# A change to a kernel

A Trainium2 kernel in raw Bass. Each change is traced through the code before it is run; then its result is given, and at the end why.

## The inputs

From the reference program:

~~~python
kernel_name = 'mk_gnn_preln_d2_gnn_r64_dba9a5'
~~~

The reference program's inputs, by name, type and shape:

~~~text
x: float32 [100000, 16]
src: int32 [50000]
dst: int32 [50000]
edge_attr_16: float32 [50000, 16]
edge_attr_8: float32 [50000, 8]
L0_gnn_W1: float32 [8, 64]
L0_gnn_b1: float32 [64]
L0_gnn_W2: float32 [64, 256]
L0_gnn_b2: float32 [256]
L0_gnn_root: float32 [16, 16]
L0_gnn_bias: float32 [16]
L0_gnn_ln_w: float32 [16]
L0_gnn_ln_b: float32 [16]
L1_gnn_W_msg: float32 [16, 256]
L1_gnn_b_msg: float32 [256]
L1_gnn_W_attn: float32 [16, 256]
L1_gnn_b_attn: float32 [256]
~~~

## The kernel

This version passes the check below. Parts that the changes do not touch are left out, as marked.

~~~python
from contextlib import ExitStack
import concourse.bass as bass
from concourse import mybir
F32 = mybir.dt.float32
I32 = mybir.dt.int32
BF16 = mybir.dt.bfloat16
ALU = mybir.AluOpType
ACT = mybir.ActivationFunctionType
X = mybir.AxisListType.X
N = 100000
E = 50000
C = 16
P = 125
T = E // P
CT = 8
CE = CT * P
NCH = T // CT
NP = N // P
NS = NP // NCH
W = C * C
HID = 64
K8 = 8
ENDS = 2 * T
EP = 100
EG = ENDS // EP
SPLITC = E // 8 // (NCH // 2)
NB = 10
NN = NP // NB
EPS = 1e-5
SKIP = float(1 << 20)
BIG = 3.0e38
LINKS1 = 52
STEPS = NCH * 4
class Chain:
    def __init__(self, sem):
        self.sem, self.count, self.loop = sem, 0, None
    def next(self):
        self.count += 1
        if self.loop is None:
            return self.count
        i, first, per = self.loop
        return i * per + (self.count - first * per)
    def enter(self, i, first, per):
        self.loop = (i, first, per)
        self.start = self.count
    def leave(self, times):
        per = self.loop[2]
        assert self.count - self.start == per, (self.count, self.start, per)
        self.count = self.start + times * per
        self.loop = None
def gnn_kernel(nc, x, src_cols, dst, dst_cols, ends, end_cols, ea16T, ea8T, W1, b1, W2, b2, root, bias, ln_w, ln_b,
               Wm, bm, Wa, ba, ident, fold, out, part=2):
    agg_tab = nc.dram_tensor("agg_tab", [N, C + 1], F32, kind="Internal").ap()
    ft_tab = nc.dram_tensor("ft_tab", [N, C], F32, kind="Internal").ap()
    x1_tab = nc.dram_tensor("x1_tab", [N, C], F32, kind="Internal").ap()
    stack_tab = nc.dram_tensor("stack_tab", [6 * C, E], BF16, kind="Internal").ap()
    flag_tab = nc.dram_tensor("flag_tab", [E], F32, kind="Internal").ap()
    row_tab = nc.dram_tensor("row_tab", [4, T, 2, W], F32, kind="Internal").ap()
    with ExitStack() as ctx:
        def sb(name, shape, dt=F32):
            return ctx.enter_context(nc.sbuf_tensor(name, shape, dt))
        def sem(name):
            return ctx.enter_context(nc.semaphore(name))
        def sem2(name):
            return [sem(f"{name}_even"), sem(f"{name}_odd")]
        hb = sb("hb", [P, NP * C])
# ... lines 67 to 81 left out
        col_i = sb("col_i", [P, NCH, CT], I32)
# ... lines 83 to 86 left out
        ARENA = 27400
        arena = sb("arena", [128, ARENA])
        place = [0]
        def carve(rows, cols, dt=F32):
            words = cols if dt != BF16 else cols // 2
            a = arena[0:rows, place[0]:place[0] + words]
            place[0] += words
            assert place[0] <= ARENA, place[0]
            return a if dt == F32 else a.bitcast(dt)
        rr = carve(P, NP * C)
        base = place[0]
        xin = [carve(P, (CT + NS) * C).rearrange("p (t c) -> p t c", c=C) for _ in range(2)]
# ... lines 99 to 101 left out
        src0 = [carve(P, CT, I32) for _ in range(2)]
        ea8 = [carve(K8, CE) for _ in range(2)]
        dstb = [carve(P, CE, I32) for _ in range(2)]
        hid = [carve(HID + 1, CE) for _ in range(2)]
        S0 = [carve(P, CT * P).rearrange("p (t e) -> p t e", t=CT) for _ in range(2)]
# ... lines 107 to 109 left out
        sc0 = [carve(P, CT, I32) for _ in range(2)]
        dc0 = carve(P, CT)
        hT = carve(128, 2 * P).rearrange("p (g e) -> p g e", g=2)
        spx = carve(128, SPLITC)
# ... lines 114 to 116 left out
        top0 = place[0]
        place[0] = 0
# ... lines 119 to 127 left out
        e_n = carve(EP, EG, I32)
        e_1 = carve(EP, EG)
        e_2 = carve(EP, EG)
        zero = carve(P, 17 * 400)
        assert place[0] <= base
        place[0] = base
        ag = [carve(P, NN * (C + 1)).rearrange("p (n c) -> p n c", n=NN) for _ in range(2)]
        xn = [carve(P, NN * C).rearrange("p (n c) -> p n c", n=NN) for _ in range(2)]
        nt = carve(P, NN * C).rearrange("p (n c) -> p n c", n=NN)
# ... lines 137 to 140 left out
        place[0] = 0
        src1 = [carve(P, CT, I32) for _ in range(2)]
# ... lines 143 to 150 left out
        sc1 = [carve(P, CT, I32) for _ in range(2)]
# ... lines 152 to 156 left out
        MT = [carve(P, 2 * W).rearrange("p (t w) -> p t w", t=2) for _ in range(2)]
# ... lines 158 to 166 left out
        top1, place[0] = place[0] - 2 * CT * C, base1
# ... lines 168 to 173 left out
        place[0] = base1
        bm_m, bm_x, bm_c, bm_w, bm_a = (carve(128, 2 * ENDS).rearrange("p (h e) -> p h e", h=2) for _ in range(5))
        assert place[0] <= base1 + 4 * EG * W
        place[0] = base1
        fin = [carve(P, NN * C) for _ in range(3)]
        bank = [ctx.enter_context(nc.psum_tensor(f"bank{i}", [128, 512], F32)) for i in range(8)]
        s_const = sem("s_const")
        s_dload = sem("s_dload")
        s_zero = sem("s_zero")
        s_zeroed = sem("s_zeroed")
        s_flag = sem("s_flag")
        s_flagst = sem("s_flagst")
        s_root0 = sem("s_root0")
        s_ones = sem("s_ones")
# ... lines 188 to 193 left out
        l0_in = sem2("l0_in")
# ... lines 195 to 203 left out
        l0_rootc = sem("l0_rootc")
        l0_msg = sem("l0_msg")
        l0_seg = sem("l0_seg")
        l0_segc = sem("l0_segc")
        l0_put = sem2("l0_put")
        l0_gate = sem("l0_gate")
        sp_in = sem("sp_in")
        sp_done = sem("sp_done")
        sp_out = sem("sp_out")
        l0_run = sem("l0_run")
# ... lines 214 to 223 left out
        l1_in = sem2("l1_in")
        l1_got = sem2("l1_got")
        l1_gate = sem("l1_gate")
        l1_sp = sem("l1_sp")
        l1_ones = sem("l1_ones")
        l1_pre = sem("l1_pre")
# ... lines 230 to 240 left out
        l1_R = sem("l1_R")
        l1_w = sem("l1_w")
        l1_F = sem("l1_F")
        l1_S = sem("l1_S")
        l1_L = sem("l1_L")
        l1_ac = sem("l1_ac")
        l1_rowd = sem2("l1_rowd")
        l1_rowl = sem2("l1_rowl")
        l1_rowa = sem2("l1_rowa")
# ... lines 250 to 253 left out
        l1_Fc = sem("l1_Fc")
        l1_put = sem2("l1_put")
# ... lines 256 to 264 left out
        def wait_pos(eng, s, value):
            if not (isinstance(value, int) and value <= 0):
                eng.wait_ge(s, value)
        def valid(i, k):
            return not isinstance(i, int) or 0 <= 8 * i + k < STEPS
        def run_slots(eng, slot, chain=None, links=0):
            turns = STEPS // 8
            for k in range(8):
                slot(0, k)
            with eng.Fori(1, turns - 1) as i:
                if chain:
                    chain.enter(i, 1, links)
                for k in range(8):
                    slot(i, k)
            if chain:
                chain.leave(turns - 2)
            for k in range(8):
                slot(turns - 1, k)
            for k in range(5):
                slot(turns, k)
        def both(a):
            return a.rearrange("p (t w) -> p t w", t=2)
        block = ctx.enter_context(nc.Block())
        def bcast_rows(ap, rows, cols):
            return ap.rearrange("(a n) -> a n", a=1).broadcast_to([rows, cols])
        x_part = x.rearrange("(p n) c -> p (n c)", p=P)
        @block.sync
        def _(sp):
            for dst_ap, src_ap in (
                (d_i, dst_cols), (d_first, bcast_rows(dst_cols[0, :], P, T)),
                (d_last, bcast_rows(dst_cols[P - 1, :], P, T)), (dn, dst.rearrange("(p n) -> p n", p=100)),
                (e_b, bcast_rows(ends[0:ENDS], 128, ENDS)), (e_c, end_cols[0:EP, :]),
                (e_n, end_cols[EP:2 * EP, :]),
            ):
                sp.dma_start(dst_ap, src_ap).then_inc(s_dload, 16)
            sp.wait_ge(s_pad, 1)
            sp.dma_start(d_next[0:P - 1, :], dst_cols[1:P, :]).then_inc(s_dload, 16)
            for dst_ap, src_ap in (
                (ident_sb[:, :], ident), (fold_sb[:, :], fold), (w1_sb[:, :], W1),
# ... lines 304 to 312 left out
            for n in range(8):
                sp.dma_start(root_sb[n * C:(n + 1) * C, n * C:(n + 1) * C], root).then_inc(s_const, 16)
                sp.dma_start(bias_row[0:1, n * C:(n + 1) * C], bias.rearrange("(a n) -> a n", a=1)).then_inc(s_const, 16)
            def load(i, b):
                c = 2 * i + b
                if not (isinstance(i, int) and i == 0):
                    sp.wait_ge(l0_msg, c - 1)
                    sp.wait_ge(l0_seg, c - 1)
                sp.dma_start(src0[b], src_cols[:, bass.ds(c * CT, CT)]).then_inc(l0_in[b], 16)
                sp.dma_start(ea8[b], ea8T[:, bass.ds(c * CE, CE)]).then_inc(l0_in[b], 16)
                sp.dma_start(dstb[b], bcast_rows(dst[bass.ds(c * CE, CE)], P, CE)).then_inc(l0_in[b], 16)
                sp.dma_start(xin[b][:, CT:, :].rearrange("p t c -> p (t c)"),
                             x_part[:, bass.ds(c * NS * C, NS * C)]).then_inc(l0_in[b], 16)
                if b == 1:
                    if not (isinstance(i, int) and i == 0):
                        sp.wait_ge(sp_done, i)
                    sp.dma_start(spx, ea16T.rearrange("c (b n) -> (c b) n", b=8)[:, bass.ds(i * SPLITC, SPLITC)]
                                 ).then_inc(sp_in, 16)
            load(0, 0)
            load(0, 1)
            with sp.Fori(1, NCH // 2) as i:
                load(i, 0)
                load(i, 1)
            sp.wait_ge(l0_put[0], 128 * (NCH // 2))
            sp.wait_ge(l0_put[1], 128 * (NCH // 2))
            sp.wait_ge(l0_end, 16 * EG)
            sp.wait_ge(l0_rootc, NCH)
            sp.wait_ge(sp_out, 96 * (NCH // 2))
            for k in range(NB):
                if k >= 2:
# ... lines 343 to 352 left out
            def load1(i, k):
                c, b = 2 * i + k // 4, (k % 8) // 4
                wait_pos(sp, l1_A, 8 * (c - 1))
                sp.sem_inc(l1_sp, 1)
                wait_pos(sp, l1_M, 4 * (c - 1))
                sp.sem_inc(l1_sp, 1)
                sp.dma_start(src1[b], src_cols[:, bass.ds(c * CT, CT)]).then_inc(l1_in[b], 16)
                sp.dma_start(stk[b][0:6 * C, :], stack_tab[:, bass.ds(c * CE, CE)]).then_inc(l1_in[b], 16)
                sp.dma_start(flg[b], bcast_rows(flag_tab[bass.ds(c * CE, CE)], 128, CE)).then_inc(l1_in[b], 16)
                sp.dma_start(dsb[b], bcast_rows(dst[bass.ds(c * CE, CE)], P, CE)).then_inc(l1_in[b], 16)
            def rows_of(m, i, k):
                return row_tab[m, bass.ds(16 * i + 2 * k, 2), :, :].rearrange("t q w -> q t w")
            def slot(i, k):
                if k % 4 == 1 and valid(i, k + 3):
                    load1(i, k + 3)
                if valid(i, k - 3):
                    n, q = 8 * i + k - 3, (k - 3) % 2
                    sp.wait_ge(l1_d, n + 1)
                    sp.sem_inc(l1_sp, 1)
                    sp.dma_start(rows_of(0, i, k - 3), En[(k - 3) % 8][0:P:P - 1, :, 1, :]).then_inc(l1_rowd[q], 16)
                    sp.dma_start(rows_of(1, i, k - 3), dd[q][0:P:P - 1, :, :]).then_inc(l1_rowd[q], 16)
                if valid(i, k - 4):
                    n, q = 8 * i + k - 4, k % 2
                    sp.wait_ge(l1_ln, n + 1)
                    sp.sem_inc(l1_sp, 1)
                    sp.dma_start(rows_of(2, i, k - 4), lnd[q][0:P:P - 1, :, :]).then_inc(l1_rowl[q], 16)
                if valid(i, k - 5):
                    n, q = 8 * i + k - 5, (k - 5) % 2
                    sp.wait_ge(l1_ac, n + 1)
                    sp.sem_inc(l1_sp, 1)
                    sp.dma_start(rows_of(3, i, k - 5), both(arow[q])).then_inc(l1_rowa[q], 16)
            load1(0, 0)
            run_slots(sp, slot)
            for q in range(2):
                sp.wait_ge(l1_rowd[q], 16 * STEPS)
# ... lines 388 to 390 left out
            for m in range(4):
                sp.dma_start(rows4[m], row_tab[m, :, :, :].rearrange("t q w -> (t q) w")
                             .rearrange("(g p) w -> p g w", p=EP)).then_inc(b_in, 16)
            sp.wait_ge(l1_put[0], 128 * (NCH // 2))
            sp.wait_ge(l1_put[1], 128 * (NCH // 2))
            sp.wait_ge(b_put, 16 * EG)
            for k in range(NB + 2):
# ... lines 398 to 410 left out
        def _(pool):
            pool.memset(root_sb[:, :], 0.0).then_inc(s_root0, 1)
            pool.memset(zero, 0.0).then_inc(s_zero, 1)
            def gather(i, b):
                pool.wait_ge(l0_in[b], 64 * (i + 1))
                pool.sem_inc(l0_gate, 1)
                for t in range(CT):
                    pool.indirect_dma_start(out=xin[b][:, t, :], out_offset=None, in_=x,
                                            in_offset=bass.IndirectOffsetOnAxis(ap=src0[b][:, t:t + 1], axis=0)
                                            ).then_inc(l0_got[b], 16)
            def scatter(i, b):
                pool.wait_ge(l0_segc, 2 * i + b + 1)
                pool.sem_inc(l0_gate, 1)
                for t in range(CT):
                    pool.indirect_dma_start(out=agg_tab, out_offset=bass.IndirectOffsetOnAxis(ap=sc0[b][:, t:t + 1], axis=0),
                                            in_=segs[b][:, t, :], in_offset=None,
                                            bounds_check=N - 1, oob_is_err=False).then_inc(l0_put[b], 16)
            gather(0, 0)
            gather(0, 1)
            pool.wait_ge(s_zeroed, 64)
            with pool.Fori(1, NCH // 2) as i:
                scatter(i - 1, 0)
                gather(i, 0)
                scatter(i - 1, 1)
                gather(i, 1)
            scatter(NCH // 2 - 1, 0)
            scatter(NCH // 2 - 1, 1)
            pool.wait_ge(l0_runc, 1)
            for g in range(EG):
                pool.indirect_dma_start(out=agg_tab, out_offset=bass.IndirectOffsetOnAxis(ap=idx_e[:, g:g + 1], axis=0),
                                        in_=end_seg[:, g, :], in_offset=None,
                                        bounds_check=N - 1, oob_is_err=False).then_inc(l0_end, 16)
            for k in range(NB):
                pool.wait_ge(n_silu, k + 1)
                pool.wait_ge(n_in[k % 2], 32 * (k // 2 + 1))
                pool.tensor_tensor(hb[:, k * NN * C:(k + 1) * NN * C], ns[0].rearrange("p n c -> p (n c)"),
                                   xn[k % 2].rearrange("p n c -> p (n c)"), ALU.add).then_inc(n_x1, 1)
            if part == 1:
                return
            pool.wait_ge(n_out, 16 * NB)
            def gather1(i, b):
                c = 2 * i + b
                pool.wait_ge(l1_in[b], 64 * (i + 1))
                if not (isinstance(i, int) and i == 0):
                    pool.wait_ge(l1_pre, c - 1)
                pool.sem_inc(l1_gate, 1)
                for t in range(CT):
                    pool.indirect_dma_start(out=rows1[b][:, t, :], out_offset=None, in_=x1_tab,
                                            in_offset=bass.IndirectOffsetOnAxis(ap=src1[b][:, t:t + 1], axis=0)
                                            ).then_inc(l1_got[b], 16)
            def scatter1(i, b):
                pool.wait_ge(l1_Fc, 2 * i + b + 1)
                pool.sem_inc(l1_gate, 1)
                for t in range(CT):
                    pool.indirect_dma_start(out=ft_tab, out_offset=bass.IndirectOffsetOnAxis(ap=sc1[b][:, t:t + 1], axis=0),
                                            in_=fts[b][:, t, :], in_offset=None,
                                            bounds_check=N - 1, oob_is_err=False).then_inc(l1_put[b], 16)
            gather1(0, 0)
            gather1(0, 1)
            with pool.Fori(1, NCH // 2) as i:
                scatter1(i - 1, 0)
                gather1(i, 0)
                scatter1(i - 1, 1)
                gather1(i, 1)
            scatter1(NCH // 2 - 1, 0)
            scatter1(NCH // 2 - 1, 1)
            pool.wait_ge(b_fc, 1)
            for g in range(EG):
                pool.indirect_dma_start(out=ft_tab, out_offset=bass.IndirectOffsetOnAxis(ap=idx_e[:, g:g + 1], axis=0),
# ... lines 480 to 482 left out
        def _(pe):
            pe.wait_ge(s_const, 16 * 28)
            pe.wait_ge(s_ones, 1)
            def weights(i, b, s):
                c = 2 * i + b
                if not (isinstance(i, int) and i == 0 and b == 0 and s < 2):
                    pe.wait_ge(l0_prod, 4 * c + s - 1)
                for k in range(2):
                    t = 2 * s + k
                    ins = pe.matmul(bank[s % 2][0:P, k * W:(k + 1) * W], hid[b][:, t * P:(t + 1) * P], w2_sb[:, :],
                                    start=True, stop=True)
                ins.then_inc(l0_w, 1)
            def chunk(i, b):
                c = 2 * i + b
                pe.wait_ge(l0_in[b], 64 * (i + 1))
                if not (isinstance(i, int) and i == 0 and b == 0):
                    pe.wait_ge(l0_h, c)
                for k in range(2):
                    ins = pe.matmul(bank[2 + k][0:HID, 0:CE // 2], w1_sb[:, :], ea8[b][:, k * CE // 2:(k + 1) * CE // 2],
                                    start=True, stop=True)
                ins.then_inc(l0_z, 1)
                pe.wait_ge(l0_h, c + 1)
                weights(i, b, 0)
                weights(i, b, 1)
                pe.wait_ge(l0_hx, c + 1)
                if not (isinstance(i, int) and i == 0 and b == 0):
                    pe.wait_ge(l0_htc, c)
                for g in range(2):
                    ins = pe.transpose(bank[4][:, g * 128:g * 128 + P],
                                       hx[:, CT + 8 * g:CT + 8 * g + 8, :].rearrange("p t c -> p (t c)"),
                                       ident_sb[0:P, 0:P])
                ins.then_inc(l0_ht, 1)
                weights(i, b, 2)
                weights(i, b, 3)
                pe.wait_ge(l0_htc, c + 1)
                if not (isinstance(i, int) and i == 0 and b == 0):
                    pe.wait_ge(l0_rootc, c)
                for g in range(2):
                    pe.matmul(bank[5][0:P, g * 128:(g + 1) * 128], hT[:, g, :], root_sb[:, :], start=True, stop=False)
                    ins = pe.matmul(bank[5][0:P, g * 128:(g + 1) * 128], ones_row[:, :], bias_row[:, :],
                                    start=False, stop=True)
                ins.then_inc(l0_root, 1)
                pe.wait_ge(l0_msg, c + 1)
                if not (isinstance(i, int) and i == 0 and b == 0):
                    pe.wait_ge(l0_segc, c)
                for t in range(CT):
                    pe.matmul(bank[6][0:P, t * (C + 1):(t + 1) * (C + 1)], S0[b][:, t, :], msg[b][:, t, :],
                              start=True, stop=True)
                    ins = pe.matmul(bank[7][0:C + 1, 2 * t:2 * t + 2], msg[b][:, t, :], S0[b][:, t, 0:P:P - 1],
                                    start=True, stop=True)
                ins.then_inc(l0_seg, 1)
            chunk(0, 0)
            chunk(0, 1)
# ... lines 536 to 548 left out
            def edge_weights(i, k):
                b, s = (k % 8) // 4, k % 4
                n = 8 * i + k
                if s == 0:
                    if isinstance(i, int):
                        pe.wait_ge(l1_in[b], 64 * (n // 8 + 1))
                    else:
                        pe.wait_ge(l1_in[b], 64 * (i + k // 8 + 1))
                for t in range(2):
                    wait_pos(pe, l1_e, 2 * n + t - 1)
                    pe.matmul(bank[t][0:P, :], stk[b][:, (2 * s + t) * P:(2 * s + t + 1) * P], wstack[:, :],
                              start=True, stop=True).then_inc(l1_A, 1)
            def slot(i, k):
                if valid(i, k):
                    edge_weights(i, k)
                if valid(i, k - 4):
                    n, q, b, s = 8 * i + k - 4, k % 2, ((k - 4) % 8) // 4, k % 4
                    pe.wait_ge(l1_ex, n + 1)
                    wait_pos(pe, l1_ln, n)
                    for t in range(2):
                        ins = pe.matmul(bank[5][0:P, t * W:(t + 1) * W], Sm[b][:, 2 * s + t, :], ex[q][:, t, :],
                                        start=True, stop=True)
                    ins.then_inc(l1_D, 1)
                if valid(i, k - 1):
                    n = 8 * i + k - 1
                    pe.wait_ge(l1_e, 2 * n + 2)
                    wait_pos(pe, l1_M, n)
                    for t in range(2):
                        for h in range(2):
                            ins = pe.transpose(bank[2][:, (2 * h + t) * P:(2 * h + t + 1) * P],
                                               En[(k - 1) % 8][:, t, 1, h * 128:(h + 1) * 128], ident_sb[0:P, 0:P])
                    ins.then_inc(l1_T, 1)
                if valid(i, k - 2):
                    n, q = 8 * i + k - 2, k % 2
                    pe.wait_ge(l1_M, n + 1)
                    wait_pos(pe, l1_MTc, n)
                    for t in range(2):
                        for h in range(2):
                            ins = pe.transpose(bank[3][0:P, (2 * t + h) * 128:(2 * t + h + 1) * 128],
                                               Mx[q][:, h, t * P:(t + 1) * P], ident_sb[:, :])
                    ins.then_inc(l1_MT, 1)
                if valid(i, k - 5):
                    n, q, b, s = 8 * i + k - 5, (k - 5) % 2, ((k - 5) % 8) // 4, (k - 5) % 4
                    pe.wait_ge(l1_w, n + 1)
                    wait_pos(pe, l1_ac, n)
                    if s == 0:
                        wait_pos(pe, l1_Fc, 2 * i + (k - 5) // 4)
                    for t in range(2):
                        tt = 2 * s + t
                        pe.matmul(bank[6][0:P, b * 128 + tt * C:b * 128 + (tt + 1) * C], Sm[b][:, tt, :], vr[q][:, t, :],
                                  start=True, stop=True)
                        ins = pe.matmul(bank[7][0:2, t * W:(t + 1) * W], Sm[b][:, tt, 0:P:P - 1], wv[q][:, t, :],
                                        start=True, stop=True)
                    ins.then_inc(l1_F, 1)
                if valid(i, k - 2):
                    n, q, b, s = 8 * i + k - 2, k % 2, ((k - 2) % 8) // 4, (k - 2) % 4
                    pe.wait_ge(l1_MTc, n + 1)
                    wait_pos(pe, l1_d, n)
                    if s == 0:
                        pe.wait_ge(l1_L, 2 * i + (k - 2) // 4 + 1)
                    for t in range(2):
                        ins = pe.matmul(bank[4][0:P, t * W:(t + 1) * W], Lm[b][:, 2 * s + t, :], MT[q][:, t, :],
                                        start=True, stop=True)
                    ins.then_inc(l1_B, 1)
            run_slots(pe, slot)
            pe.wait_ge(b_row, 2)
            pe.wait_ge(l1_Fc, NCH)
            for j in range(12):
                m, h, r = j // 4, j // 2 % 2, j % 2
# ... lines 618 to 628 left out
            ins.then_inc(b_f, 1)
        @block.scalar
        def _(act):
            act.wait_ge(s_zero, 1)
            for tab, w in ((agg_tab, C + 1), (ft_tab, C)):
                flat = tab.rearrange("(p n) c -> p (n c)", p=P)
                for k in range(2):
                    half = NP * w // 2
                    act.dma_start(flat[:, k * half:(k + 1) * half], zero[:, 0:half]).then_inc(s_zeroed, 16)
            act.wait_ge(s_flag, 1)
            act.dma_start(flag_tab.rearrange("(p n) -> p n", p=100), dq).then_inc(s_flagst, 16)
            act.wait_ge(s_wsplit, 1)
# ... lines 641 to 643 left out
                act.dma_start(wstack[6 * C + k:6 * C + k + 1, :], wpart[C:C + 1, k, :]).then_inc(s_wstack, 16)
            act.wait_ge(s_const, 16 * 28)
            act.wait_ge(s_cols, 1)
            act.wait_ge(s_zeroed, 64)
            act.wait_ge(s_flagst, 16)
            def chunk(i, b):
                c = 2 * i + b
                act.wait_ge(l0_z, c + 1)
                if not (isinstance(i, int) and i == 0):
                    act.wait_ge(l0_w, 4 * (c - 1))
                z = [bank[2 + k][0:HID, 0:CE // 2] for k in range(2)]
                for k in range(2):
                    ins = nc.scalar.activation(hid[b][0:HID, k * CE // 2:(k + 1) * CE // 2], z[k], ACT.Silu,
                                               bias=b1_sb[:, 0:1])
                ins.then_inc(l0_h, 1)
                act.wait_ge(l0_ht, c + 1)
                if not (isinstance(i, int) and i == 0 and b == 0):
                    act.wait_ge(l0_root, c)
                nc.scalar.activation(hT, bank[4][:, 0:256].rearrange("p (g e) -> p g e", g=2)[:, :, 0:P],
                                     ACT.Copy).then_inc(l0_htc, 1)
                act.wait_ge(l0_root, c + 1)
                nc.scalar.activation(rr[:, bass.ds(c * NS * C, NS * C)], bank[5][0:P, 0:NS * C],
                                     ACT.Copy).then_inc(l0_rootc, 1)
                act.wait_ge(l0_seg, c + 1)
                if not (isinstance(i, int) and i == 0):
                    act.wait_ge(l0_put[b], 128 * i)
                nc.scalar.activation(bound0[:, bass.ds(c * 2 * CT, 2 * CT)], bank[7][0:C + 1, 0:2 * CT], ACT.Copy)
                nc.scalar.activation(segs[b].rearrange("p t c -> p (t c)"), bank[6][0:P, 0:CT * (C + 1)],
                                     ACT.Copy).then_inc(l0_segc, 1)
                if b == 1:
                    act.wait_ge(sp_done, i + 1)
                    for j, k in enumerate((0, 0, 1, 1, 0, 2)):
                        act.dma_start(stack_tab[j * C:(j + 1) * C, :].rearrange("c (b n) -> (c b) n", b=8)
                                      [:, bass.ds(i * SPLITC, SPLITC)], spb[:, k, :]).then_inc(sp_out, 16)
            chunk(0, 0)
            chunk(0, 1)
            with act.Fori(1, NCH // 2) as i:
                chunk(i, 0)
                chunk(i, 1)
            act.wait_ge(l0_runT, 1)
# ... lines 684 to 704 left out
            def slot(i, k):
                if k == 0:
                    act.preload_act_table_set("natural_log_exp_and_others")
                if valid(i, k - 4):
                    n, q = 8 * i + k - 4, k % 2
                    act.wait_ge(l1_D, n + 1)
                    wait_pos(act, l1_rowl[q], 8 * (n - k % 2))
                    wait_pos(act, l1_w, n - 1)
                    nc.scalar.activation(lnd[q], both(bank[5][0:P, :]), ACT.Ln).then_inc(l1_ln, 1)
                    act.wait_ge(l1_ln, n + 1)
                    nc.scalar.activation(Rd[q], lnd[q], ACT.Exp, scale=-1.0).then_inc(l1_R, 1)
                if valid(i, k - 2):
                    n, q = 8 * i + k - 2, k % 2
                    act.wait_ge(l1_MT, n + 1)
                    wait_pos(act, l1_B, n - 1)
                    nc.scalar.activation(MT[q], both(bank[3][0:P, :]), ACT.Copy).then_inc(l1_MTc, 1)
                if k % 4 == 1 and valid(i, k - 1):
                    b, c = (k % 8) // 4, 2 * i + k // 4
                    act.wait_ge(l1_S, c + 1)
                    wait_pos(act, l1_B, 4 * (c - 1))
                    for t in range(CT):
                        ins = nc.scalar.activation(Lm[b][:, t, :], Sm[b][:, t, :], ACT.Copy,
                                                   scale=dc1[b][:, 1, t:t + 1])
                    ins.then_inc(l1_L, 1)
                if valid(i, k - 5):
                    n, q = 8 * i + k - 5, (k - 5) % 2
                    act.wait_ge(l1_F, n + 1)
                    wait_pos(act, l1_rowa[q], 8 * (n - (k - 5) % 2))
                    nc.scalar.activation(arow[q], bank[7][0:2, :], ACT.Copy).then_inc(l1_ac, 1)
                    if (k - 5) % 4 == 3:
                        b, c = ((k - 5) % 8) // 4, 2 * i + (k - 5) // 4
                        wait_pos(act, l1_put[b], 128 * (i + (k - 5) // 8))
                        nc.scalar.activation(fts[b].rearrange("p t c -> p (t c)"), bank[6][0:P, b * 128:(b + 1) * 128],
                                             ACT.Copy).then_inc(l1_Fc, 1)
                if valid(i, k - 2):
                    n, q = 8 * i + k - 2, k % 2
                    act.wait_ge(l1_d, n + 1)
                    wait_pos(act, l1_w, n - 1)
                    nc.scalar.activation(ex[q], dd[q], ACT.Exp).then_inc(l1_ex, 1)
# ... lines 744 to 758 left out
        def _(dve):
            ch = Chain(s_dve)
            V = nc.vector
            def link(ins):
                ins.then_inc(s_dve, 1)
                dve.wait_ge(s_dve, ch.next())
            def rstd(y, v, t, total):
                link(V.tensor_scalar(v, total, 1.0 / C, EPS, ALU.mult, ALU.add))
                link(V.tensor_scalar(y.bitcast(I32), v.bitcast(I32), -0.5, 1597463007.0, ALU.mult, ALU.add))
                for _ in range(3):
                    link(V.scalar_tensor_tensor(t, y, -0.5, v, ALU.mult, ALU.mult))
                    link(V.tensor_tensor(t, t, y, ALU.mult))
                    link(V.scalar_tensor_tensor(y, t, 1.5, y, ALU.add, ALU.mult))
            def wide(a, rows):
                return a.rearrange("p (n a) -> p n a", a=1).broadcast_to([P, rows, C])
# ... lines 774 to 777 left out
            V.memset(ones_row[:, :], 1.0).then_inc(s_ones, 1)
            dve.wait_ge(s_dload, 16 * 8)
            link(V.tensor_copy(c1, d_i))
            link(V.tensor_copy(col_f[:, :, 0, :], c1.rearrange("p (c t) -> p c t", t=CT)))
# ... lines 782 to 803 left out
            link(V.tensor_scalar(dq, dq, 2.0, -1.0, ALU.mult, ALU.add))
            V.tensor_scalar(dq, dq, BIG, None, ALU.mult).then_inc(s_flag, 1)
            dve.wait_ge(s_const, 16 * 28)
            link(V.tensor_copy(wpart[:, 0, :], wf_sb[:, :]))
# ... lines 808 to 810 left out
            V.tensor_copy(wpart[:, 2, :], wres[:, :]).then_inc(s_wsplit, 1)
            V.memset(sc0[0], 0).then_inc(s_cols, 1)
            R = CT + NS
            def layernorm(xi, b_c):
                tot, v, y, t = (st[:, k, :] for k in range(4))
                link(V.tensor_reduce(tot, xi, X, ALU.add))
                link(V.tensor_scalar(tot, tot, -1.0 / C, None, ALU.mult))
                link(V.tensor_tensor(xi, xi, wide(tot, R), ALU.add))
                link(V.tensor_tensor(sq, xi, xi, ALU.mult))
                link(V.tensor_reduce(tot, sq, X, ALU.add))
                rstd(y, v, t, tot)
                link(V.tensor_tensor(sq, xi, wide(y, R), ALU.mult))
            def chunk(i, b):
                c = 2 * i + b
                dve.wait_ge(l0_got[b], 128 * (i + 1))
                dve.wait_ge(l0_in[b], 64 * (i + 1))
                layernorm(xin[b], c)
                if not (isinstance(i, int) and i == 0 and b == 0):
                    dve.wait_ge(l0_ht, c)
                ins = V.tensor_scalar(hx, sq, 0.0, None, ALU.max)
                ins.then_inc(l0_hx, 1)
                dve.wait_ge(l0_hx, c + 1)
                V.tensor_tensor(hb[:, bass.ds(c * NS * C, NS * C)].rearrange("p (n c) -> p n c", c=C), hx[:, CT:, :],
                                lnb_sb[:, :].rearrange("p (a c) -> p a c", a=1).broadcast_to([P, NS, C]), ALU.add)
                link(V.tensor_copy(dc0, col_f[:, bass.ds(c, 1), 0, :].rearrange("p a t -> p (a t)")))
                if not (isinstance(i, int) and i == 0):
                    dve.wait_ge(l0_seg, c - 1)
                    dve.wait_ge(l0_put[b], 128 * i)
                V.tensor_copy(sc0[b], col_i[:, bass.ds(c, 1), :].rearrange("p a t -> p (a t)"))
                for t in range(CT):
                    V.tensor_scalar(S0[b][:, t, :], dstb[b][:, t * P:(t + 1) * P], dc0[:, t:t + 1], None, ALU.is_equal)
                for s in range(4):
                    dve.wait_ge(l0_w, 4 * c + s + 1)
                    V.tensor_tensor(prod[s % 2].rearrange("p (r o) -> p r o", o=C),
                                    bank[s % 2][0:P, :].rearrange("p (r o) -> p r o", o=C),
                                    hx[:, 2 * s:2 * s + 2, :].rearrange("p t (c a) -> p (t c) a", a=1)
                                    .broadcast_to([P, 2 * C, C]), ALU.mult).then_inc(l0_prod, 1)
                    dve.wait_ge(l0_prod, 4 * c + s + 1)
                    ins = V.tensor_reduce(msg[b][:, 2 * s:2 * s + 2, 0:C],
                                          prod[s % 2].rearrange("p (t i o) -> p t o i", t=2, i=C), X, ALU.add)
                ins.then_inc(l0_msg, 1)
                if b == 1:
                    dve.wait_ge(sp_in, 16 * (i + 1))
                    if not (isinstance(i, int) and i == 0):
                        dve.wait_ge(sp_out, 96 * i)
                    link(V.tensor_copy(spb[:, 0, :], spx))
                    link(V.tensor_tensor(spr, spx, spb[:, 0, :], ALU.subtract))
                    link(V.tensor_copy(spb[:, 1, :], spr))
                    link(V.tensor_tensor(spr, spr, spb[:, 1, :], ALU.subtract))
                    V.tensor_copy(spb[:, 2, :], spr).then_inc(sp_done, 1)
            before = ch.count
            chunk(0, 0)
# ... lines 863 to 868 left out
            ch.leave(NCH // 2 - 1)
            dve.wait_ge(l0_segc, NCH)
            link(V.tensor_tensor(bound0[:, :], bound0[:, :], live_e[0:C + 1, :], ALU.mult))
            V.tensor_tensor_scan(bound0[:, :], same_e[0:C + 1, :], bound0[:, :], 0.0, ALU.mult, ALU.add
# ... lines 873 to 902 left out
            def prelude(i, b):
# ... lines 904 to 914 left out
                wait_pos(dve, l1_L, c - 1)
                V.tensor_scalar(h1[b], sq1, 0.0, None, ALU.max).then_inc(l1_pre, 1)
                link(V.tensor_copy(dc1[b], col_f[:, bass.ds(c, 1), :, :].rearrange("p a k t -> p (a k) t")))
            def same_segment(i, b):
                c = 2 * i + b
                wait_pos(dve, l1_F, 4 * (c - 1))
                wait_pos(dve, l1_put[b], 128 * i)
                V.tensor_copy(sc1[b], col_i[:, bass.ds(c, 1), :].rearrange("p a t -> p (a t)"))
                V.tensor_tensor(Sm[b], dsb[b].rearrange("p (t e) -> p t e", e=P),
                                dc1[b][:, 0, :].rearrange("p (t a) -> p t a", a=1).broadcast_to([P, CT, P]),
                                ALU.is_equal).then_inc(l1_S, 1)
            def slot(i, k):
                if valid(i, k) and k % 4 == 0:
                    prelude(i, k // 4)
                if valid(i, k):
                    n, b, s = 8 * i + k, k // 4, k % 4
                    wait_pos(dve, l1_rowd[k % 2], 16 * (n - 6 - k % 2))
                    for t in range(2):
                        dve.wait_ge(l1_A, 2 * n + t + 1)
                        V.tensor_tensor(En[k % 8][:, t, :, :].rearrange("p m (i o) -> p m i o", o=C),
                                        bank[t][0:P, :].rearrange("p (m i o) -> p m i o", m=2, o=C),
                                        h1[b][:, 2 * s + t, :].rearrange("p (m i o) -> p m i o", m=1, o=1)
                                        .broadcast_to([P, 2, C, C]), ALU.mult).then_inc(l1_e, 1)
                if valid(i, k) and k % 4 == 1:
                    same_segment(i, k // 4)
                if valid(i, k - 1):
                    n, b, s, q = 8 * i + k - 1, ((k - 1) % 8) // 4, (k - 1) % 4, (k - 1) % 2
                    dve.wait_ge(l1_T, n + 1)
                    wait_pos(dve, l1_MT, n - 1)
                    for h in range(2):
                        ins = V.tensor_tensor_scan(Mx[q][:, h, :], flg[b][:, 2 * s * P:(2 * s + 2) * P],
                                                   bank[2][:, h * 2 * P:(h + 1) * 2 * P], 0.0, ALU.min, ALU.max)
                    ins.then_inc(l1_M, 1)
                if valid(i, k - 4):
                    n, q = 8 * i + k - 4, k % 2
                    dve.wait_ge(l1_R, n + 1)
                    wait_pos(dve, l1_F, n - 1)
                    link(V.tensor_tensor(at, ex[q], Rd[q], ALU.mult))
                    link(V.tensor_tensor(wv[q], at, En[(k - 4) % 8][:, :, 0, :], ALU.mult))
                    V.tensor_reduce(vr[q], wv[q].rearrange("p t (i o) -> p t o i", i=C), X, ALU.add).then_inc(l1_w, 1)
                if valid(i, k - 2):
                    n, q = 8 * i + k - 2, k % 2
                    dve.wait_ge(l1_B, n + 1)
                    wait_pos(dve, l1_ex, n - 1)
                    wait_pos(dve, l1_rowd[q], 16 * (n - k % 2))
                    V.tensor_tensor(dd[q], En[(k - 2) % 8][:, :, 1, :], both(bank[4][0:P, :]),
                                    ALU.subtract).then_inc(l1_d, 1)
# ... lines 962 to 964 left out
            dve.wait_ge(b_Tc, 12)
            dve.wait_ge(l1_Fc, NCH)
            V.tensor_scalar(bm_nf, live_e[:, :], 2.0, -1.0, ALU.mult, ALU.add)
            link(V.tensor_scalar(bm_sf, same_e[:, :], 2.0, -1.0, ALU.mult, ALU.add))
# ... lines 969 to 991 left out
_OUTS = [((N, C), 'float32')]
PART = 2
def kernel(**inputs):
# ... lines 995 to 1000 left out
    dst_tiles = a["dst"].reshape(T, P)
    ends = _np.concatenate([dst_tiles[:, [0, P - 1]].reshape(-1), _np.full(1, -1, a["dst"].dtype)])
    sent = {
# ... lines 1004 to 1011 left out
        "fold": _np.tile(_np.eye(C, dtype=_np.float32), (8, 1)),
    }
    arrays, args = {}, []
    for name, value in sent.items():
        value = _np.ascontiguousarray(value)
        arrays[f"in_{name}_dram"] = value
        args.append(nc.dram_tensor(f"in_{name}_dram", value.shape, _mybir.dt.from_np(value.dtype),
                                   kind="ExternalInput").ap())
    for i, (shape, dtype) in enumerate(_OUTS):
        args.append(nc.dram_tensor(f"out_{i}_dram", shape, _mybir.dt.from_np(_np.dtype(dtype)),
# ... lines 1022 to 1026 left out
~~~

## The check

Each version is built for the chip and then run in the instruction-level simulator with its race detector on. The run must end, and the outputs must be finite and agree with the reference within bounds. A version can fail by a data race, a semaphore race, a deadlock, NaN or inf, wrong values, a read of memory that it has not written, or a refusal by the build. The simulator fills memory that was never written with NaN and refuses most reads of bytes that still belong to an earlier tile.

## Change 1, to the kernel above

~~~diff
--- before.py
+++ after.py
@@ -128,8 +128,9 @@
         e_n = carve(EP, EG, I32)
         e_1 = carve(EP, EG)
         e_2 = carve(EP, EG)
-        zero = carve(P, 17 * 400)
         assert place[0] <= base
+        place[0] = top0
+        zero = carve(P, NP * (C + 1) // 8)
         place[0] = base
         ag = [carve(P, NN * (C + 1)).rearrange("p (n c) -> p n c", n=NN) for _ in range(2)]
         xn = [carve(P, NN * C).rearrange("p (n c) -> p n c", n=NN) for _ in range(2)]
@@ -181,6 +182,7 @@
         s_dload = sem("s_dload")
         s_zero = sem("s_zero")
         s_zeroed = sem("s_zeroed")
+        s_zeroed_ft = sem("s_zeroed_ft")
         s_flag = sem("s_flag")
         s_flagst = sem("s_flagst")
         s_root0 = sem("s_root0")
@@ -205,6 +207,7 @@
         l0_msg = sem("l0_msg")
         l0_seg = sem("l0_seg")
         l0_segc = sem("l0_segc")
+        l0_sc = sem("l0_sc")
         l0_put = sem2("l0_put")
         l0_gate = sem("l0_gate")
         sp_in = sem("sp_in")
@@ -241,6 +244,8 @@
         l1_R = sem("l1_R")
         l1_w = sem("l1_w")
         l1_F = sem("l1_F")
+        l1_idx = sem2("l1_idx")
+        l1_sc = sem("l1_sc")
         l1_S = sem("l1_S")
         l1_L = sem("l1_L")
         l1_ac = sem("l1_ac")
@@ -280,7 +285,7 @@
                 chain.leave(turns - 2)
             for k in range(8):
                 slot(turns - 1, k)
-            for k in range(5):
+            for k in range(6):
                 slot(turns, k)
         def both(a):
             return a.rearrange("p (t w) -> p t w", t=2)
@@ -290,6 +295,22 @@
         x_part = x.rearrange("(p n) c -> p (n c)", p=P)
         @block.sync
         def _(sp):
+            def load(i, b):
+                c = 2 * i + b
+                if not (isinstance(i, int) and i == 0):
+                    sp.wait_ge(l0_msg, c - 1)
+                    sp.wait_ge(l0_seg, c - 1)
+                sp.dma_start(src0[b], src_cols[:, bass.ds(c * CT, CT)]).then_inc(l0_in[b], 16)
+                sp.dma_start(ea8[b], ea8T[:, bass.ds(c * CE, CE)]).then_inc(l0_in[b], 16)
+                sp.dma_start(dstb[b], bcast_rows(dst[bass.ds(c * CE, CE)], P, CE)).then_inc(l0_in[b], 16)
+                sp.dma_start(xin[b][:, CT:, :].rearrange("p t c -> p (t c)"),
+                             x_part[:, bass.ds(c * NS * C, NS * C)]).then_inc(l0_in[b], 16)
+                if b == 1:
+                    if not (isinstance(i, int) and i == 0):
+                        sp.wait_ge(sp_done, i)
+                    sp.dma_start(spx, ea16T.rearrange("c (b n) -> (c b) n", b=8)[:, bass.ds(i * SPLITC, SPLITC)]
+                                 ).then_inc(sp_in, 16)
+            load(0, 0)
             for dst_ap, src_ap in (
                 (d_i, dst_cols), (d_first, bcast_rows(dst_cols[0, :], P, T)),
                 (d_last, bcast_rows(dst_cols[P - 1, :], P, T)), (dn, dst.rearrange("(p n) -> p n", p=100)),
@@ -313,22 +334,6 @@
             for n in range(8):
                 sp.dma_start(root_sb[n * C:(n + 1) * C, n * C:(n + 1) * C], root).then_inc(s_const, 16)
                 sp.dma_start(bias_row[0:1, n * C:(n + 1) * C], bias.rearrange("(a n) -> a n", a=1)).then_inc(s_const, 16)
-            def load(i, b):
-                c = 2 * i + b
-                if not (isinstance(i, int) and i == 0):
-                    sp.wait_ge(l0_msg, c - 1)
-                    sp.wait_ge(l0_seg, c - 1)
-                sp.dma_start(src0[b], src_cols[:, bass.ds(c * CT, CT)]).then_inc(l0_in[b], 16)
-                sp.dma_start(ea8[b], ea8T[:, bass.ds(c * CE, CE)]).then_inc(l0_in[b], 16)
-                sp.dma_start(dstb[b], bcast_rows(dst[bass.ds(c * CE, CE)], P, CE)).then_inc(l0_in[b], 16)
-                sp.dma_start(xin[b][:, CT:, :].rearrange("p t c -> p (t c)"),
-                             x_part[:, bass.ds(c * NS * C, NS * C)]).then_inc(l0_in[b], 16)
-                if b == 1:
-                    if not (isinstance(i, int) and i == 0):
-                        sp.wait_ge(sp_done, i)
-                    sp.dma_start(spx, ea16T.rearrange("c (b n) -> (c b) n", b=8)[:, bass.ds(i * SPLITC, SPLITC)]
-                                 ).then_inc(sp_in, 16)
-            load(0, 0)
             load(0, 1)
             with sp.Fori(1, NCH // 2) as i:
                 load(i, 0)
@@ -356,15 +361,21 @@
                 sp.sem_inc(l1_sp, 1)
                 wait_pos(sp, l1_M, 4 * (c - 1))
                 sp.sem_inc(l1_sp, 1)
-                sp.dma_start(src1[b], src_cols[:, bass.ds(c * CT, CT)]).then_inc(l1_in[b], 16)
                 sp.dma_start(stk[b][0:6 * C, :], stack_tab[:, bass.ds(c * CE, CE)]).then_inc(l1_in[b], 16)
                 sp.dma_start(flg[b], bcast_rows(flag_tab[bass.ds(c * CE, CE)], 128, CE)).then_inc(l1_in[b], 16)
                 sp.dma_start(dsb[b], bcast_rows(dst[bass.ds(c * CE, CE)], P, CE)).then_inc(l1_in[b], 16)
+            def load_idx(i, k):
+                c, b = 2 * i + k // 4, (k % 8) // 4
+                wait_pos(sp, l1_pre, c - 1)
+                sp.sem_inc(l1_sp, 1)
+                sp.dma_start(src1[b], src_cols[:, bass.ds(c * CT, CT)]).then_inc(l1_idx[b], 16)
             def rows_of(m, i, k):
                 return row_tab[m, bass.ds(16 * i + 2 * k, 2), :, :].rearrange("t q w -> q t w")
             def slot(i, k):
                 if k % 4 == 1 and valid(i, k + 3):
                     load1(i, k + 3)
+                if k % 4 == 2 and valid(i, k + 6):
+                    load_idx(i, k + 6)
                 if valid(i, k - 3):
                     n, q = 8 * i + k - 3, (k - 3) % 2
                     sp.wait_ge(l1_d, n + 1)
@@ -381,6 +392,8 @@
                     sp.wait_ge(l1_ac, n + 1)
                     sp.sem_inc(l1_sp, 1)
                     sp.dma_start(rows_of(3, i, k - 5), both(arow[q])).then_inc(l1_rowa[q], 16)
+            load_idx(0, 0)
+            load_idx(0, 4)
             load1(0, 0)
             run_slots(sp, slot)
             for q in range(2):
@@ -420,6 +433,7 @@
                                             ).then_inc(l0_got[b], 16)
             def scatter(i, b):
                 pool.wait_ge(l0_segc, 2 * i + b + 1)
+                pool.wait_ge(l0_sc, 2 * i + b + 1)
                 pool.sem_inc(l0_gate, 1)
                 for t in range(CT):
                     pool.indirect_dma_start(out=agg_tab, out_offset=bass.IndirectOffsetOnAxis(ap=sc0[b][:, t:t + 1], axis=0),
@@ -427,12 +441,12 @@
                                             bounds_check=N - 1, oob_is_err=False).then_inc(l0_put[b], 16)
             gather(0, 0)
             gather(0, 1)
-            pool.wait_ge(s_zeroed, 64)
+            pool.wait_ge(s_zeroed, 128)
             with pool.Fori(1, NCH // 2) as i:
+                gather(i, 0)
                 scatter(i - 1, 0)
-                gather(i, 0)
+                gather(i, 1)
                 scatter(i - 1, 1)
-                gather(i, 1)
             scatter(NCH // 2 - 1, 0)
             scatter(NCH // 2 - 1, 1)
             pool.wait_ge(l0_runc, 1)
@@ -447,33 +461,36 @@
                                    xn[k % 2].rearrange("p n c -> p (n c)"), ALU.add).then_inc(n_x1, 1)
             if part == 1:
                 return
+            pool.wait_ge(s_zeroed_ft, 128)
             pool.wait_ge(n_out, 16 * NB)
-            def gather1(i, b):
-                c = 2 * i + b
-                pool.wait_ge(l1_in[b], 64 * (i + 1))
-                if not (isinstance(i, int) and i == 0):
-                    pool.wait_ge(l1_pre, c - 1)
+            def gather1(i, d):
+                b = d % 2
+                pool.wait_ge(l1_idx[b], 16 * (i + d // 2 + 1))
+                wait_pos(pool, l1_pre, 2 * i + d - 1)
                 pool.sem_inc(l1_gate, 1)
                 for t in range(CT):
                     pool.indirect_dma_start(out=rows1[b][:, t, :], out_offset=None, in_=x1_tab,
                                             in_offset=bass.IndirectOffsetOnAxis(ap=src1[b][:, t:t + 1], axis=0)
                                             ).then_inc(l1_got[b], 16)
-            def scatter1(i, b):
-                pool.wait_ge(l1_Fc, 2 * i + b + 1)
+            def scatter1(i, d):
+                b = d % 2
+                pool.wait_ge(l1_Fc, 2 * i + d + 1)
+                pool.wait_ge(l1_sc, 2 * i + d + 1)
                 pool.sem_inc(l1_gate, 1)
                 for t in range(CT):
                     pool.indirect_dma_start(out=ft_tab, out_offset=bass.IndirectOffsetOnAxis(ap=sc1[b][:, t:t + 1], axis=0),
                                             in_=fts[b][:, t, :], in_offset=None,
                                             bounds_check=N - 1, oob_is_err=False).then_inc(l1_put[b], 16)
-            gather1(0, 0)
-            gather1(0, 1)
-            with pool.Fori(1, NCH // 2) as i:
-                scatter1(i - 1, 0)
-                gather1(i, 0)
-                scatter1(i - 1, 1)
+            for c in range(3):
+                gather1(0, c)
+            with pool.Fori(1, NCH // 2 - 1) as i:
                 gather1(i, 1)
-            scatter1(NCH // 2 - 1, 0)
-            scatter1(NCH // 2 - 1, 1)
+                scatter1(i, -2)
+                gather1(i, 2)
+                scatter1(i, -1)
+            gather1(0, NCH - 1)
+            for c in range(NCH - 4, NCH):
+                scatter1(0, c)
             pool.wait_ge(b_fc, 1)
             for g in range(EG):
                 pool.indirect_dma_start(out=ft_tab, out_offset=bass.IndirectOffsetOnAxis(ap=idx_e[:, g:g + 1], axis=0),
@@ -551,9 +568,9 @@
                 n = 8 * i + k
                 if s == 0:
                     if isinstance(i, int):
-                        pe.wait_ge(l1_in[b], 64 * (n // 8 + 1))
+                        pe.wait_ge(l1_in[b], 48 * (n // 8 + 1))
                     else:
-                        pe.wait_ge(l1_in[b], 64 * (i + k // 8 + 1))
+                        pe.wait_ge(l1_in[b], 48 * (i + k // 8 + 1))
                 for t in range(2):
                     wait_pos(pe, l1_e, 2 * n + t - 1)
                     pe.matmul(bank[t][0:P, :], stk[b][:, (2 * s + t) * P:(2 * s + t + 1) * P], wstack[:, :],
@@ -629,12 +646,14 @@
             ins.then_inc(b_f, 1)
         @block.scalar
         def _(act):
+            def clear(tab, w, zeroed):
+                eighth = NP * w // 8
+                for k in range(8):
+                    act.dma_start(tab.rearrange("(p n) c -> p (n c)", p=P)[:, k * eighth:(k + 1) * eighth],
+                                  zero[:, 0:eighth]).then_inc(zeroed, 16)
             act.wait_ge(s_zero, 1)
-            for tab, w in ((agg_tab, C + 1), (ft_tab, C)):
-                flat = tab.rearrange("(p n) c -> p (n c)", p=P)
-                for k in range(2):
-                    half = NP * w // 2
-                    act.dma_start(flat[:, k * half:(k + 1) * half], zero[:, 0:half]).then_inc(s_zeroed, 16)
+            act.wait_ge(s_dload, 16 * 8)
+            clear(agg_tab, C + 1, s_zeroed)
             act.wait_ge(s_flag, 1)
             act.dma_start(flag_tab.rearrange("(p n) -> p n", p=100), dq).then_inc(s_flagst, 16)
             act.wait_ge(s_wsplit, 1)
@@ -644,7 +663,6 @@
                 act.dma_start(wstack[6 * C + k:6 * C + k + 1, :], wpart[C:C + 1, k, :]).then_inc(s_wstack, 16)
             act.wait_ge(s_const, 16 * 28)
             act.wait_ge(s_cols, 1)
-            act.wait_ge(s_zeroed, 64)
             act.wait_ge(s_flagst, 16)
             def chunk(i, b):
                 c = 2 * i + b
@@ -677,6 +695,7 @@
                                       [:, bass.ds(i * SPLITC, SPLITC)], spb[:, k, :]).then_inc(sp_out, 16)
             chunk(0, 0)
             chunk(0, 1)
+            clear(ft_tab, C, s_zeroed_ft)
             with act.Fori(1, NCH // 2) as i:
                 chunk(i, 0)
                 chunk(i, 1)
@@ -835,10 +854,8 @@
                 link(V.tensor_copy(dc0, col_f[:, bass.ds(c, 1), 0, :].rearrange("p a t -> p (a t)")))
                 if not (isinstance(i, int) and i == 0):
                     dve.wait_ge(l0_seg, c - 1)
-                    dve.wait_ge(l0_put[b], 128 * i)
-                V.tensor_copy(sc0[b], col_i[:, bass.ds(c, 1), :].rearrange("p a t -> p (a t)"))
-                for t in range(CT):
-                    V.tensor_scalar(S0[b][:, t, :], dstb[b][:, t * P:(t + 1) * P], dc0[:, t:t + 1], None, ALU.is_equal)
+                V.tensor_tensor(S0[b], dstb[b].rearrange("p (t e) -> p t e", e=P),
+                                dc0.rearrange("p (t a) -> p t a", a=1).broadcast_to([P, CT, P]), ALU.is_equal)
                 for s in range(4):
                     dve.wait_ge(l0_w, 4 * c + s + 1)
                     V.tensor_tensor(prod[s % 2].rearrange("p (r o) -> p r o", o=C),
@@ -849,6 +866,9 @@
                     ins = V.tensor_reduce(msg[b][:, 2 * s:2 * s + 2, 0:C],
                                           prod[s % 2].rearrange("p (t i o) -> p t o i", t=2, i=C), X, ALU.add)
                 ins.then_inc(l0_msg, 1)
+                if not (isinstance(i, int) and i == 0):
+                    dve.wait_ge(l0_put[b], 128 * i)
+                V.tensor_copy(sc0[b], col_i[:, bass.ds(c, 1), :].rearrange("p a t -> p (a t)")).then_inc(l0_sc, 1)
                 if b == 1:
                     dve.wait_ge(sp_in, 16 * (i + 1))
                     if not (isinstance(i, int) and i == 0):
@@ -918,8 +938,6 @@
             def same_segment(i, b):
                 c = 2 * i + b
                 wait_pos(dve, l1_F, 4 * (c - 1))
-                wait_pos(dve, l1_put[b], 128 * i)
-                V.tensor_copy(sc1[b], col_i[:, bass.ds(c, 1), :].rearrange("p a t -> p (a t)"))
                 V.tensor_tensor(Sm[b], dsb[b].rearrange("p (t e) -> p t e", e=P),
                                 dc1[b][:, 0, :].rearrange("p (t a) -> p t a", a=1).broadcast_to([P, CT, P]),
                                 ALU.is_equal).then_inc(l1_S, 1)
@@ -937,6 +955,10 @@
                                         .broadcast_to([P, 2, C, C]), ALU.mult).then_inc(l1_e, 1)
                 if valid(i, k) and k % 4 == 1:
                     same_segment(i, k // 4)
+                if k % 4 == 1 and valid(i, k - 9):
+                    c, b = 2 * i + (k - 9) // 4, ((k - 9) % 8) // 4
+                    wait_pos(dve, l1_put[b], 128 * (i + (k - 9) // 8))
+                    V.tensor_copy(sc1[b], col_i[:, bass.ds(c, 1), :].rearrange("p a t -> p (a t)")).then_inc(l1_sc, 1)
                 if valid(i, k - 1):
                     n, b, s, q = 8 * i + k - 1, ((k - 1) % 8) // 4, (k - 1) % 4, (k - 1) % 2
                     dve.wait_ge(l1_T, n + 1)
~~~

### Trace

1. The diff, in order.
- `zero` moves from below `base` to `top0`, width NP*17/8 = 1700 words.
- New semaphores: s_zeroed_ft, l0_sc, l1_idx (pair), l1_sc.
- `run_slots` tail goes from 5 to 6 slots, for every engine that calls it.
- SP: `load` and `load(0, 0)` move ahead of the constant loads. src1 leaves `load1` for `load_idx` on l1_idx.
- Pool: scatter waits on l0_sc; the s_zeroed wait becomes 128; layer 0 issues gather before scatter; layer 1 runs three gathers ahead.
- PE: l1_in counts go from 64 to 48.
- Act: `clear` uses 8 pieces; a s_dload wait is added; the s_zeroed wait is removed; ft_tab is cleared after chunk 1.
- DVE: S0 becomes one tensor_tensor; sc0 is copied after msg; sc1 is copied at slot k-9.

2. Clear sizes. Agg row: 800*17 = 13600 = 8*1700. Ft row: 800*16 = 12800 = 8*1600, within `zero`'s 1700. Eight DMAs of 16 give 128, matching both Pool waits. Act reads `zero` after `act.wait_ge(s_zero, 1)`. Agg scatters come after the s_zeroed wait, and ft scatters after `pool.wait_ge(s_zeroed_ft, 128)`.

3. Does `zero` fit? `top0 = place[0]` is taken just after the layer 0 carves. Printed carves: rr 12800, xin 768, src0 16, ea8/dstb/hid/S0 8000, sc0 16, dc0 8, hT 250, spx 250, together 22108 words. The rest is left out, so the total cannot be formed. The unprinted names used (hx, sq, msg, segs, prod, spr, spb) suggest some 3000 more, leaving room for 1700 under 27400.

4. The removed act wait on s_zeroed. It kept act's rr write off the old `zero`, which lay inside rr's words. `zero` now lies above every layer 0 carve, so rr no longer touches it. The setup buffers under rr are still guarded by s_cols and s_flagst.

5. Can later buffers overwrite `zero` while the ft clear still reads it? Node buffers start at base = 12800. ag 2720, xn 2560 and nt 1280 reach 19360, and the left-out lines add some; top0 is at least 22108. Layer 1 buffers can reach `zero`. Pool waits for s_zeroed_ft before its first gather1. A buffer fed by compute follows the prelude (partly left out), which must consume gathered rows1: h1, then En, then bank 2, Mx, MT, dd, ex. SP's `load1(0, 0)` has no such chain, since SP's printed waits do not include s_zeroed_ft. Its targets stk, flg and dsb are in left-out carves. The carve starts at word 0 with src1; if those load buffers follow it, they end near 5000, far below 22108. The printed lines show no overlap, but this remains the riskiest spot.

6. Early `load(0, 0)`. It writes src0[0], ea8[0], dstb[0] and xin[0], all carved at or above base. Setup carves are held below by `assert place[0] <= base`. `bcast_rows` and `x_part` are defined before the block. Four DMAs give l0_in[0] = 64, as Pool, PE and DVE expect.

7. Act's new `s_dload` wait: 7 DMAs plus d_next = 8, so 128 is the full count. d_next waits on s_pad, whose setter is left out. DVE already waits for the same 128 before its setup. The first act output needed elsewhere comes after that, and no cycle is visible.

8. Layer 0 Pool order. Trip i issues g(2i), s(2i-2), g(2i+1), s(2i-1). g(2i) needs load 2i, which needs msg and seg of chunk 2i-2. Act on chunk 2i-2 needs put of 2i-4, issued in trip i-1. s(2i-2) needs segc and l0_sc of 2i-2; that sc0 copy waits only for put 2i-4. At i=1: g2 needs chunk 0 msg/seg, then s0, g3, s1. At i=24: g48, s46, g49, s47, then s48, s49. DVE sc0 for chunk c waits for put of c-2; g(c) precedes s(c-2), and s(c-2) needs nothing after chunk c-2. For c=2i+1, s(2i-1) directly follows g(2i+1). There is no cycle.

9. sc0 hazards. The copy is after `dve.wait_ge(l0_put[b], 128 * i)`, so scatter c-2 has finished with the indices, and scatter c waits for l0_sc = c+1. Only DVE increments l0_sc. Nothing links S0 to the put wait that moved; S0[b] is kept by `dve.wait_ge(l0_seg, c - 1)`, still in front.

10. S0's tensor_tensor: output [125,8,125]; in0 int32 dstb viewed [125,8,125]; in1 dc0 [125,8] broadcast. All three start at partition 0 in SBUF. The Trainium skill states that integer operands are converted to fp32 and are exact below 2^24; node numbers are under 100000. dc0 is written by a `link`, which waits. PE reads S0 after l0_msg, incremented later on DVE, after waits on DVE's own l0_prod. Neither changed line is a link, so chain counts stay.

11. load_idx. SP slots k=2 and 6 call load_idx(i, 8) and (i, 12): chunks 2i+2 (b=0) and 2i+3 (b=1). Chunks 0 and 1 come first, i=0 gives 2 and 3, i=23 gives 48 and 49, and i=24 is invalid. So 25 loads per parity. Before overwriting src1[b] it waits l1_pre ≥ c-1, meaning prelude c-2 has used gather c-2. src1[1] is now written earlier, but it sits at words 8-15 beside src1[0], under the same part of rr.

12. Layer 1 gathers: 0, 1, 2; trip i issues g(2i+1), s(2i-2), g(2i+2), s(2i-1) for i = 1..23. First trip: g3, s0, g4, s1; last: g47, s44, g48, s45. Then g49, s46..s49. Index counts: d=2 at i=0 waits 32; (i,1) waits 16(i+1); (i,2) waits 16(i+2); d=49 waits 400 = 16*25. All match. With negative d, Python gives -2%2 = 0 and -1%2 = 1.

13. sc1 slots. Chunk c is copied at step 4c+9: slot(1,1) c=0, slot(1,5) c=1, slot(25,1) c=48, slot(25,5) c=49. The sixth tail slot is exactly what c=49 needs. For other engines slot(25,5) tests valid(25,0): 200 < 200 is false, so nothing is issued. The put value at i=1 is 128*0, and at i=2 is 128, scatter c-2 on that parity.

14. Does this deadlock? DVE at step 4c+9 waits put c-2, which needs sc of c-2 (step 4c+1) and Fc of c-2 (act step 4c). Pool stands ahead of s(2i-2) at g(2i+1), needing prelude 2i-1 (step 8i-4) and index 2i+1 (SP step 8i-2). DVE's wait for put 2i-2 comes at step 8i+9. Prelude 2i at step 8i has gather 2i issued before s(2i-3), whose sc is at step 8i-3. Everything needed lies earlier.

15. l1_in. Three DMAs now give 48 per chunk, and PE waits 48. PE's l1_A orders dsb for DVE at slot k%4==1. A further l1_in wait in the left-out prelude lines cannot be seen. `l1_idx` has ordered increments: a later load on a parity is issued only after the earlier was consumed.

16. Weighing. No printed line gives a fault; counts, slots and order close. The riskiest access is the late ft clear reading `zero` against layer 1 writes, closed for compute by `pool.wait_ge(s_zeroed_ft, 128)` ahead of the gathers. Unseen carves and the prelude leave some doubt. The forecast is a pass.

Verdict before the run: it passes the check (chance of passing: 80 in 100).

### Result

The version passed the check.

## Why change 1 passed

A near version failed with a semaphore race:

~~~text
SemaphoreRace: Activation (I-2591) increments semaphore 103:s_zeroed from 128 to 144 and is not ordered after Pool (I-814)'s wait for it >= 128, which can be met by Activation (I-2540) (incremented it to 16), Activation (I-2541) (incremented it to 32), Activation (I-2542) (incremented it to 48), Activation (I-2543) (incremented it to 64), Activation (I-2544) (incremented it to 80), Activation (I-2545) (incremented it to 96), Activation (I-2546) (incremented it to 112), Activation (I-2547) (incremented it to 128) and also by Activation (I-2541) (incremented it to 32), Activation (I-2542) (incremented it to 48), Activation (I-2543) (incremented it to 64), Activation (I-2544) (incremented it to [cut]
~~~

From that version to this one:

~~~diff
--- before.py
+++ after.py
@@ -183,4 +183,5 @@
         s_zero = sem("s_zero")
         s_zeroed = sem("s_zeroed")
+        s_zeroed_ft = sem("s_zeroed_ft")
         s_flag = sem("s_flag")
         s_flagst = sem("s_flagst")
@@ -461,5 +462,5 @@
             if part == 1:
                 return
-            pool.wait_ge(s_zeroed, 256)
+            pool.wait_ge(s_zeroed_ft, 128)
             pool.wait_ge(n_out, 16 * NB)
             def gather1(i, d):
@@ -646,12 +647,12 @@
         @block.scalar
         def _(act):
-            def clear(tab, w):
+            def clear(tab, w, zeroed):
                 eighth = NP * w // 8
                 for k in range(8):
                     act.dma_start(tab.rearrange("(p n) c -> p (n c)", p=P)[:, k * eighth:(k + 1) * eighth],
-                                  zero[:, 0:eighth]).then_inc(s_zeroed, 16)
+                                  zero[:, 0:eighth]).then_inc(zeroed, 16)
             act.wait_ge(s_zero, 1)
             act.wait_ge(s_dload, 16 * 8)
-            clear(agg_tab, C + 1)
+            clear(agg_tab, C + 1, s_zeroed)
             act.wait_ge(s_flag, 1)
             act.dma_start(flag_tab.rearrange("(p n) -> p n", p=100), dq).then_inc(s_flagst, 16)
@@ -695,5 +696,5 @@
             chunk(0, 0)
             chunk(0, 1)
-            clear(ft_tab, C)
+            clear(ft_tab, C, s_zeroed_ft)
             with act.Fori(1, NCH // 2) as i:
                 chunk(i, 0)
~~~

The place most easily broken is the split of the table clear. The earlier kernel cleared both tables in four DMAs (4*16 = 64) on `s_zeroed`, and its waits asked for the whole 64. This change removes the scalar engine's `act.wait_ge(s_zeroed, 64)` and issues the `ft_tab` clear after two chunks, with no wait by that engine for the `agg_tab` clear to land.

`clear(agg_tab, C + 1, s_zeroed)` and `clear(ft_tab, C, s_zeroed_ft)` keep the batches apart. Each ends at 8*16 = 128, exactly what Pool waits for before its scatters into that table, so no increment lies beyond either threshold.

The near version put both batches on `s_zeroed`, reaching 256. Its message names the pair: Activation I-2591 takes 128 to 144 unordered after Pool I-814's wait for 128, which other sets of increments could also meet. The rule comes from the message: a wait must not be satisfiable by different increments. The Trainium skill's DMA page agrees that a later DMA's early completions can fill an earlier one's count on a shared semaphore. On a chip: not run. The simulator pass settles nothing about the chip.

The trace in hindsight. The forecast was right. Step 2 decided it: 8*1700 = 13600, 8*1600 = 12800, and 128 for each Pool wait on its own semaphore. It matched counts without saying why one semaphore for both would fail; step 15's ordering argument speaks of the index loads.

Steps 3 and 5 rested on left-out carves and guessed sizes, and steps 5 and 15 on the partly printed prelude. The pass settles, for the simulator, the doubts over space, the late read of `zero`, and a possible unseen `l1_in` wait.

To carry over. When one batch of DMA completions is split into two that separate waits consume, check that a later increment on the same semaphore cannot help meet the first wait; here each batch has its own semaphore and its full count.
